# A change to a kernel

A Trainium2 kernel in raw Bass. Each change is traced through the code before it is run; then its result is given, and at the end why.

## The inputs

From the reference program:

~~~python
kernel_name = 'mk_decoder_preln_d1_seqx_r4_b5a06d'
~~~

The reference program's inputs, by name, type and shape:

~~~text
x: float32 [8, 256, 512]
ctx_1024: float32 [8, 256, 256]
fside_BxSx2_0: float32 [8, 256, 2]
L0_attn_wqkv: float32 [1536, 512]
L0_attn_wg: float32 [512, 512]
L0_attn_wo: float32 [512, 512]
L0_attn_gn_weight: float32 [8]
L0_attn_gn_bias: float32 [8]
L0_xattn_Wq: float32 [512, 512]
L0_xattn_Wkv: float32 [256, 1024]
L0_xattn_Wout: float32 [512, 512]
L0_xattn_bout: float32 [512]
L0_ffn_gate_w: float32 [8, 512]
L0_ffn_expert_fc1: float32 [8, 352, 512]
L0_ffn_expert_fc2: float32 [8, 352, 512]
L0_ffn_expert_proj: float32 [8, 512, 352]
L0_ffn_shared_fc1: float32 [1408, 512]
L0_ffn_shared_fc2: float32 [1408, 512]
L0_ffn_shared_proj: float32 [512, 1408]
L0_ffn_shared_gate_w: float32 [1, 512]
~~~

## The kernel

This version passes the check below. Parts that the changes do not touch are left out, as marked.

~~~python
from contextlib import ExitStack
import concourse.bass as bass
import numpy as np
from concourse import mybir
FP32 = mybir.dt.float32
FP32R = mybir.dt.float32r
FP16 = mybir.dt.float16
BF16 = mybir.dt.bfloat16
I32 = mybir.dt.int32
ALU = mybir.AluOpType
ACT = mybir.ActivationFunctionType
AX = mybir.AxisListType
P = 128
B, S, C = 8, 256, 512
# ... lines 15 to 18 left out
RH, RD, ROT = 8, 64, 32
XH, XD, CTXW = 32, 16, 256
CKT = CTXW // P
# ... lines 22 to 25 left out
def matmul3(nc, out, left, right, start, stop):
    (lh, ll), (rh, rl) = left, right
    nc.tensor.matmul(out, ll, rh, start=start, stop=False)
    nc.tensor.matmul(out, lh, rl, start=False, stop=False)
    return nc.tensor.matmul(out, lh, rh, start=False, stop=stop)
class Chain:
    def __init__(self, engine, sem, per=0, turn=0, base=0):
        self.engine, self.sem, self.per, self.turn, self.base, self.n = engine, sem, per, turn, base, 0
    def step(self, instruction):
        instruction.then_inc(self.sem, 1)
        self.n += 1
        self.engine.wait_ge(self.sem, self.turn * self.per + (self.base + self.n))
class First:
    def __init__(self, nc):
        def sb(stack, name, shape, dt=FP32):
            return stack.enter_context(nc.sbuf_tensor("a_first_" + name, shape, dt))
        with ExitStack() as view:
            self.xh, self.xl = (sb(view, k, [P, KT, S], FP32R) for k in ("xh", "xl"))
            self.ch, self.cl = (sb(view, k, [P, CKT, S], FP32R) for k in ("ch", "cl"))
            self.craw = sb(view, "craw", [P, CKT, S])
            ac, hi, bs = sb(view, "ac", [P, 2, 2, S]), sb(view, "hi", [P, 2, 2, S], FP32R), sb(view, "bs", [P, 2, 2, S])
        with ExitStack() as view:
            sb(view, "under_lo", [P, 2 * KT * S + 3 * CKT * S + 2 * 4 * S])
# ... lines 49 to 54 stand in the diff
            at = slice(f % 2 * 8 + e, f % 2 * 8 + 8, 2)
            for which, packed in enumerate(packs):
                sp.dma_start(as_f32(packed[64 * e:64 * e + 3 * XD + 2, 4 * f:4 * f + 4, :]), pack_dram[g, which, :, at, f // 2, :])\
                    .then_inc(self.chunk_in[f], 16)
def retention(nc, X, slots, first, packs, table, x_dram, wa_dram, decay_dram, rot_dram, gn_dram, blk_dram, ident, ident_dram,
              wb_dram, ctx_dram, pos_dram, freq_dram, pack_dram, zero_dram, row_tables):
    TWO_PI = 2.0 * np.pi
    held = []
    with ExitStack() as mem:
        def sb(name, shape, dt=FP32):
            return mem.enter_context(nc.sbuf_tensor("a_" + name, shape, dt))
        def sem(name):
            held.append(nc.alloc_semaphore("a_" + name))
            return held[-1]
        raw = table
        with nc.sbuf_tensor("a_q_hi", [P, 2, 2, S], FP32R) as q_hi:
            pass
        qT, kT = sb("qT", [P, KT, S]), sb("kT", [P, KT, S])
        wh, wl = [slots[k] for k in (0, 3, 6, 8, 2)], [slots[k] for k in (1, 4, 7, 9, 5)]
        qwh, kvh, qwl, kvl = (slots[k] for k in (0, 1, 3, 4))
        decay = sb("decay", [P, RH, 384])
        rot = sb("rot", [P, TB, 2, 2, ROT])
        gn = sb("gn", [P, 2, KT])
# ... lines 78 to 90 left out
        with ExitStack() as view:
            view.enter_context(nc.sbuf_tensor("a_q_under_lo", [P, 4, 2, S], FP32))
            qset.append(view.enter_context(nc.sbuf_tensor("a_q_lo", [P, 2, 2, S], FP32R)))
        ac0, hi0, bs0, lo0 = zip(first.kset, qset)
        xh, xl = sb("xh", [P, KT, S], FP32R), sb("xl", [P, KT, S], FP32R)
        qk = sb("qk", [P, 2, TB, C])
        t1, t2 = (xn[:, t, 0:RH * ROT].rearrange("p (h d) -> p h d", h=RH) for t in range(TB))
        vraw = sb("vraw", [P, TB, C])
        graw = sb("graw", [P, KT, S])
        u = sb("u", [P, KT, S])
        gcn = sb("gcn", [P, 2, KT, S])
        gc, n = gcn[:, 0, :, :], gcn[:, 1, :, :]
        zh, zl = sb("zh", [P, KT, S], FP32R), sb("zl", [P, KT, S], FP32R)
        sd = sb("sd", [P, 2, 2, 384])
        gst, gmv = sb("gst", [P, KT, 6]), sb("gmv", [P, KT, 2])
        gsq, gm = sb("gsq", [P, KT, 1]), sb("gm", [P, KT, 2])
        gvar, ga, gb = sb("gvar", [P, KT]), sb("ga", [P, KT]), sb("gb", [P, KT])
        d, mish = u, n
        y, z = gc, u
        turns = gc[:, 0:1, :].rearrange("p o (k n) -> p (o k) n", k=2)
        def pb(name, shape):
            return mem.enter_context(nc.psum_tensor("a_" + name, shape, FP32))
        tp = pb("tp", [P, KT, S])
# ... lines 114 to 119 stand in the diff
        NPIECE = 6
        x_in = [sem("x_in%d" % k) for k in range(3)]
        x_tile_in = sem("x_tile_in")
        tile_var, tile_rstd, tile_xn, tile_tx, tile_xh, tile_xl = (
            sem("tile_" + k) for k in ("var", "rstd", "xn", "tx", "xh", "xl"))
        ident_in, rot_in, const_in = sem("ident_in"), sem("rot_in"), sem("const_in")
        raw_in = [sem("raw_in%d" % k) for k in range(NPIECE)]
        wh_done, wl_done = sem("wh_done"), sem("wl_done")
        pads = sem("pads_zeroed")
        dve_own = sem("dve_own")
        var_done, rstd_done, gvar_done, gpow_done = sem("var_done"), sem("rstd_done"), sem("gvar_done"), sem("gpow_done")
        xn_done, tx_done, xh_done = sem("xn_done"), sem("tx_done"), sem("xh_done")
        xl_done = sem("xl_done")
        gemm_done, gemm_act = sem("gemm_done"), sem("gemm_act")
        rot_done, rot_added = sem("rot_done"), sem("rot_added")
        tq_done, tk_done, q_done, k_done = sem("tq_done"), sem("tk_done"), sem("q_done"), sem("k_done")
        sc_done, sd_done = sem("sc_done"), sem("sd_done")
        ret_done = sem("ret_done")
        gc_done, u_done, n_done, d_done, mish_done = (sem(k) for k in ("gc_done", "u_done", "n_done", "d_done", "mish_done"))
        gst_done, gmm_done, gmm_read, coef_done = sem("gst_done"), sem("gmm_done"), sem("gmm_read"), sem("coef_done")
        y_done, z_done, zh_done, zl_done = sem("y_done"), sem("z_done"), sem("zh_done"), sem("zl_done")
        wo_done, added = sem("wo_done"), sem("added")
# ... lines 142 to 147 left out
        def _(sp):
# ... lines 149 to 183 left out
            sp.dma_start(first.craw[:, :, :], ctx_dram[0, :, :, :]).then_inc(ctx0_in, 16)
            sp.wait_ge(cl0_done, 1)
            sp.dma_start(first.craw[:, :, :], ctx_dram[1, :, :, :]).then_inc(first.ctx_in, 16)
            for n in range(4):
# ... lines 188 to 194 left out
                if n == 2:
# ... lines 196 to 199 left out
                    first.load_chunk(sp, packs, pack_dram, 0, 0)
            first.load_chunk(sp, packs, pack_dram, 0, 1)
            sp.wait_ge(filled, 32 * SLOTS)
        @block.tensor
        def _(pe):
            def transpose_x(b, first):
                pe.wait_ge(xn_done, b + 1)
                if not first:
# ... lines 208 to 212 left out
            def gemm_chunk(b, c, first, ks=range(KT)):
                if 0 in ks and (not first or c >= 2):
                    if first:
                        pe.wait_ge(gemm_act, c - 1)
                        pe.wait_ge(rot_done, min(c - 1, 4))
                    else:
                        pe.wait_ge(gemm_act, b * 8 + (c - 1 if c >= 2 else 0))
                        pe.wait_ge(rot_done, b * 4 + (min(c - 1, 4) if c >= 2 else 0))
                        if c < 2 and not (isinstance(b, int) and b == 1):
                            pe.wait_ge(added, b * 2 - 2 + c)
                bank = gemm[:, c % 2, :]
                t, w = c % 2, c // 2
                if first and t == 0 and w:
                    pe.wait_ge(wl_done, w + 2)
                if c >= 6:
                    for m in range(2 * (c - 6), 2 * (c - 5)):
                        for k in range(KT):
                            o = k * C + m * P
                            last = matmul3(nc, bank[:, m % 2 * S:(m % 2 + 1) * S], (wh[w][:, o:o + P], wl[w][:, o:o + P]),
# ... lines 232 to 234 left out
                for k in ks:
                    if first and c == 0 and k % 2 == 0:
                        pe.wait_ge(wl_done, k // 2 + 1)
                    o = k * C
                    last = matmul3(nc, bank, (xh[:, k, t * P:(t + 1) * P], xl[:, k, t * P:(t + 1) * P]),
# ... lines 240 to 242 left out
            def scores(b, p, first=False):
                pe.wait_ge(sd_done, b * 4 + p + 1)
                if p == 0:
                    pe.wait_ge(q_done, b + 1)
                    pe.wait_ge(k_done, b + 1)
                    if not first:
# ... lines 249 to 256 left out
            def ret(b, p):
                pe.wait_ge(sd_done, b * 4 + p + 2)
                if p == 0:
                    pe.wait_ge(y_done, b + 1)
                for j, at, cols in ((0, slice(0, S), slice(0, S)), (1, slice(P, S), slice(S, 384))):
                    for e in range(2):
                        h = 2 * p + e
                        last = nc.tensor.matmul(rt[e * RD:(e + 1) * RD, p, at], vraw[:, j, h * RD:(h + 1) * RD],
# ... lines 265 to 310 left out
                for k in range(2):
                    for t in range(TB):
                        last = nc.tensor.transpose(tp[:, g % 2 * 2 + k, t * P:(t + 1) * P], csr[:, k, g * TB + t, :], ident[:, :])
                last.then_inc(tab_mm, 1)
            def first_k(n):
                pe.wait_ge(added, (B - 2) * 2 + 2 + n)
                if n == 0:
                    pe.wait_ge(next_low, 1)
                    pe.wait_ge(cl0_done, 1)
                for r in range(2):
                    for m in range(CKT):
                        o = m * 2 * C + (2 * r + n) * P
                        last = matmul3(nc, gemm[:, n, r * S:(r + 1) * S], (kvh[:, o:o + P], kvl[:, o:o + P]),
                                       (first.ch[:, m, :], first.cl[:, m, :]), m == 0, m == CKT - 1)
                last.then_inc(kq_mm, 1)
            def first_q(n):
                pe.wait_ge(kq_read, n + 1)
                if n == 0:
                    pe.wait_ge(next_low, 2)
                for r in range(2):
                    for m in range(KT):
                        o = m * C + (2 * r + n) * P
# ... lines 333 to 338 stand in the diff
                for p in range(KT):
                    if p == 0:
                        pe.wait_ge(xl_done, b + 2)
                    gemm_chunk(b + 1, p, False, (0, 1))
                    if p + 1 < KT:
                        scores(b, p + 1)
                    gemm_chunk(b + 1, p, False, (2, 3))
                    ret(b, p)
                gemm_chunk(b + 1, 4, False)
                transpose_q(b + 1)
                gemm_chunk(b + 1, 5, False, (0, 1))
                pe.wait_ge(gst_done, b + 1)
                nc.tensor.matmul(sc[:, 0, 0:2 * KT], blk[:, :], gm[:, :, :], start=True, stop=True).then_inc(gmm_done, 1)
                gemm_chunk(b + 1, 5, False, (2, 3))
                transpose_k(b + 1)
                gemm_chunk(b + 1, 6, False)
                transpose_x(b + 2, False)
                gemm_chunk(b + 1, 7, False)
                scores(b + 1, 0)
            def last_body(b):
                output(b - 1)
                for p in range(KT):
                    if p + 1 < KT:
                        scores(b, p + 1)
                    if p < 2:
                        first_k(p)
                    if 1 <= p < 3:
                        turn_table(p - 1)
                    ret(b, p)
                turn_table(2)
                turn_table(3)
                pe.wait_ge(gst_done, b + 1)
                nc.tensor.matmul(sc[:, 0, 0:2 * KT], blk[:, :], gm[:, :, :], start=True, stop=True).then_inc(gmm_done, 1)
                first_q(0)
                turn_table(4)
                turn_table(5)
# ... lines 375 to 380 stand in the diff
                    last = nc.tensor.transpose((tp, rt)[t][:, k, t * P:(t + 1) * P], xn[:, t, k * P:(k + 1) * P], ident[:, :])
                return last
            pe.wait_ge(ident_in, 16)
            pe.wait_ge(tile_xn, 1)
            first_turn(0).then_inc(tile_tx, 1)
            pe.wait_ge(xn_done, 1)
            first_turn(1).then_inc(tx_done, 1)
            pe.wait_ge(tile_xl, 1)
            for c in range(8):
                if c == 1:
                    pe.wait_ge(xl_done, 1)
                gemm_chunk(0, c, True)
                if c == 4:
                    transpose_q(0)
                if c == 5:
                    transpose_k(0)
                if c == 6:
                    transpose_x(1, False)
            scores(0, 0, True)
            pe.wait_ge(wl_done, NPIECE)
            pe.wait_ge(const_in, 48)
            body(0, False)
# ... lines 403 to 407 left out
        def _(dve):
            def tile_at(b, t):
                return X[:, t, :] if isinstance(b, int) and b == B else X[:, b * TB + t, :]
# ... lines 411 to 430 left out
            def first_take(which, n):
# ... lines 432 to 435 left out
                src = gemm[:, n, :].rearrange("p (r s) -> p r s", s=S)
                for k, dst in enumerate((ac0[which], bs0[which])):
                    angle = table[:, k, 0:S].rearrange("p (o s) -> p o s", o=1).to_broadcast([P, 2, S])
                    last = nc.vector.tensor_tensor(dst[:, :, n, :], src, angle, ALU.mult)
                last.then_inc(kq_read, 1)
            def rotate(c, gb, first=False):
                dve.wait_ge(gemm_act, gb * 8 + c + 1)
                if not first or c:
                    dve.wait_ge(rot_added, gb * 4 + c)
                t, which = c % 2, c // 2
                src = gemm[:, c % 2, :].rearrange("p (h d) -> p h d", h=RH)
# ... lines 447 to 449 left out
                nc.vector.tensor_tensor(t1[:, :, :], src[:, :, 0:ROT], cos, ALU.mult)
                nc.vector.tensor_tensor(t2[:, :, 0:H], src[:, :, H:ROT], sin[:, :, 0:H], ALU.mult)
                nc.vector.tensor_tensor(t2[:, :, H:ROT], src[:, :, 0:H], sin[:, :, H:ROT], ALU.mult)\
# ... lines 453 to 479 left out
            def group_stats(b, p, m):
                dve.wait_ge(ret_done, b * 4 + p + 3)
                return nc.vector.bn_stats(out=gst[:, m, :], in_=rt[:, m, :])
# ... lines 483 to 520 left out
            def body(b, lead, base):
                own = Chain(dve, dve_own, 0 if isinstance(b, int) else OWN, b, base)
# ... lines 523 to 552 left out
                dve.wait_ge(y_done, b + 2)
# ... lines 554 to 556 left out
                if isinstance(b, int) and b == B - 2:
# ... lines 558 to 560 left out
            def last_body(b, base):
                own = Chain(dve, dve_own, 0, b, base)
                x_low(B, first.xh, first.xl)
# ... lines 564 to 586 left out
                dve.wait_ge(y_done, b + 2)
# ... lines 588 to 608 left out
            def first_low_x(t, high, done):
                dve.wait_ge(high, 1)
                at = slice(t * P, (t + 1) * P)
                nc.vector.tensor_tensor(xl[:, :, at], (tp, rt)[t][:, :, at], as_f32(xh[:, :, at]), ALU.subtract).then_inc(done, 1)
# ... lines 613 to 653 left out
            assert own.n == FIRST
            steps = body(0, False, FIRST)
            assert steps == FIRST + OWN, steps - FIRST
# ... lines 657 to 661 left out
        def _(act):
            def chunk_out(c, gb):
                act.wait_ge(gemm_done, gb * 8 + c + 1)
                bank = gemm[:, c % 2, :]
                if c < 4:
                    src = bank.rearrange("p (h d) -> p h d", h=RH)[:, :, ROT:RD]
                    dst = qk[:, c // 2, c % 2, :].rearrange("p (h d) -> p h d", h=RH)[:, :, ROT:RD]
                    nc.scalar.copy(dst, src).then_inc(gemm_act, 1)
                elif c < 6:
                    nc.scalar.copy(vraw[:, c - 4, :], bank).then_inc(gemm_act, 1)
                else:
                    g = 2 * (c - 6)
                    nc.scalar.copy(graw[:, g:g + 2, :].rearrange("p m s -> p (m s)"), bank).then_inc(gemm_act, 1)
            def q_out(b):
                act.wait_ge(tq_done, b + 1)
                nc.scalar.copy(qT[:, :, :], tp[:, :, :]).then_inc(q_done, 1)
            def k_out(b):
                act.wait_ge(tk_done, b + 1)
                nc.scalar.copy(kT[:, :, :], tp[:, :, :]).then_inc(k_done, 1)
            def next_high(n):
                act.wait_ge(next_in[n], 16)
                nc.scalar.copy(slots[1 - n], raw[:, n, :]).then_inc(next_done, 1)
            def normed(b):
                act.wait_ge(coef_done, b + 1)
                for m in range(KT):
                    last = nc.scalar.activation(y[:, m, :], rt[:, m, :], ACT.Identity, bias=gb[:, m:m + 1], scale=ga[:, m:m + 1])
                last.then_inc(y_done, 1)
            def first_high(which, n):
                act.wait_ge(summed0, 2 * which + n + 1)
                nc.scalar.copy(hi0[which][:, :, n, :], ac0[which][:, :, n, :]).then_inc(rh0_done, 1)
            def body(b):
                act.wait_ge(tx_done, b + 2)
                nc.scalar.copy(xh[:, :, :], tp[:, :, :]).then_inc(xh_done, 1)
# ... lines 695 to 700 left out
                if isinstance(b, int) and b == B - 2:
# ... lines 702 to 705 left out
                if isinstance(b, int) and b == B - 2:
# ... lines 707 to 711 left out
                for m in (slice(0, 2), slice(2, 4)):
                    nc.scalar.copy(zh[:, m, :], z[:, m, :]).then_inc(zh_done, 1)
                chunk_out(7, b + 1)
            def last_body(b):
                act.wait_ge(tx_done, B + 1)
                nc.scalar.copy(first.xh[:, :, :], tp[:, :, :]).then_inc(xh_done, 1)
                act.wait_ge(ctx0_in, 16)
                nc.scalar.copy(first.ch[:, :, :], first.craw[:, :, :]).then_inc(ch0_done, 1)
# ... lines 720 to 727 left out
                def table_out(a, z):
                    for g in range(a, z):
                        act.wait_ge(tab_mm, g + 1)
                        nc.scalar.copy(table[:, :, g * S:(g + 1) * S], tp[:, g % 2 * 2:g % 2 * 2 + 2, :]).then_inc(tab_read, 1)
# ... lines 732 to 739 left out
                for half, m in enumerate((slice(0, 2), slice(2, 4))):
                    act.wait_ge(z_done, b + 1 + half)
                    nc.scalar.copy(zh[:, m, :], z[:, m, :]).then_inc(zh_done, 1)
# ... lines 743 to 745 left out
            def high_piece(n):
                c, cols = part(n)
                act.wait_ge(raw_in[n], 16)
                nc.scalar.copy(wh[c][:, cols], raw[:, c % 2, cols]).then_inc(wh_done, 1)
            def first_high_x(t, turned, done):
                act.wait_ge(turned, 1)
                at = slice(t * P, (t + 1) * P)
                nc.scalar.copy(xh[:, :, at], (tp, rt)[t][:, :, at]).then_inc(done, 1)
# ... lines 754 to 776 left out
        def _(pool):
# ... lines 778 to 813 left out
            def last_body(b):
                pool.wait_ge(ch0_done, 1)
                nc.gpsimd.tensor_tensor(first.cl[:, :, :], first.craw[:, :, :], as_f32(first.ch[:, :, :]), ALU.subtract).then_inc(cl0_done, 1)
# ... lines 817 to 832 left out
            pool.sem_inc(y_done, 1)
# ... lines 834 to 844 left out
def cross_attention(nc, X, Wa, Wb, first, csT, wb_dram, ctx_dram, bout_dram, pack_dram, ident, held, final, lead, ws_dram, gate_dram, const_dram, tri_dram):
    VW = 32
    HP = XH // 2
    with ExitStack() as mem:
        def sb(name, shape, dt=FP32):
            return mem.enter_context(nc.sbuf_tensor("b_" + name, shape, dt))
        def sem(name):
            return nc.alloc_semaphore("b_" + name)
# ... lines 853 to 856 left out
        ch, cl = sb("ch", [P, CKT, S], FP32R), sb("cl", [P, CKT, S], FP32R)
        xl = sb("xl", [P, KT, S], FP32R)
        craw = sb("craw", [P, CKT, S])
# ... lines 860 to 864 left out
        vn = sb("vn", [P, TB, C])
# ... lines 866 to 869 left out
        hi = sb("hi", [P, 2, 2, S], FP32R)
        bout = sb("bout", [P, C])
        st, mv = sb("st", [P, TB, 6]), sb("mv", [P, TB, 2])
        var, rstd, spare, power = sb("var", [P, TB]), sb("rstd", [P, TB]), sb("spare", [P, 1]), sb("power", [P, 1])
        zero = sb("zero", [P, 1])
        fst, fm = sb("fst", [P, TB, 6]), sb("fm", [P, TB, 2])
        fmean, fvar, frstd = final
        mx = sb("mx", [P, TB, XH])
        nm = sb("nm", [P, TB, P])
        mT = sb("mT", [32, 2, S], FP32R)
        rs = sb("rs", [P, TB * 4])
        raw = sb("raw", [P, 2048])
        def pb(name, shape):
            return mem.enter_context(nc.psum_tensor("b_" + name, shape, FP32))
        rt = pb("rt", [P, 4, 512])
        av = pb("av", [P, 512])
        nat = pb("nat", [P, 512])
        gm = pb("gm", [P, 2, 512])
        raw_in, bout_in, ctx_in = sem("raw_in"), sem("bout_in"), first.ctx_in
        presets, dve_own = sem("presets"), sem("dve_own")
        wh_done, wl_done = sem("wh_done"), sem("wl_done")
        hi_out, lo_out = [sem("hi_out0"), sem("hi_out1")], [sem("lo_out0"), sem("lo_out1")]
# ... lines 892 to 898 stand in the diff
        row_mm, mx_done, nm_done = sem("row_mm"), sem("mx_done"), sem("nm_done")
        mt_mm, mt_done, m_moved = sem("mt_mm"), sem("mt_done"), [sem("m_moved0"), sem("m_moved1")]
        st_mm, e_done, av_done, at_done, nat_done, attn_done = (
            sem(k) for k in ("st_mm", "e_done", "av_done", "at_done", "nat_done", "attn_done"))
        block = mem.enter_context(nc.Block())
        T, LAGS, LAGV = 16, 8, 11
        PLAN = [(32, "w", 1, (0, 1)), (33, "w", 1, (2,)), (34, "w", 1, (3,)), (-14, "k", 0, (0,)), (-13, "k", 0, (1,)),
                (-12, "x", 0, (0,)), (-12, "x", 1, (0,)), (-11, "k", 1, (0, 1)),
                (-10, "q", 0, (0, 1)), (-9, "q", 0, (2,)), (-8, "q", 0, (3,)), (-8, "q", 1, (0,)), (-7, "q", 1, (1,)), (-6, "q", 1, (2, 3)),
                (27, "o", 0, (0,)), (27, "o", 1, (0,)), (-4, "v", 0, (0, 1)), (-3, "v", 1, (0,)), (-2, "v", 1, (1,)),
                (30, "w", 0, (0, 1)), (31, "w", 0, (2, 3))]
        PARTS = {"x": 1, "k": 2, "q": 4, "v": 2, "o": 1, "w": 4}
# ... lines 911 to 916 stand in the diff
        def uses(g, what, n):
            place = [use[1:] for use in ORDER].index((what, n))
            ahead = ORDER[place][0] // T
            total, per = 0, 0
            for m, use in enumerate(ORDER):
                if m % 2 == place % 2:
                    more, done = ahead - use[0] // T + (m <= place), int(use[1] in AHEAD)
                    if isinstance(g, int):
                        total += max(min(g + more, B) - done, 0)
                    else:
                        total, per = total + more - done, per + 1
            return total if isinstance(g, int) else g * per + total
        def due(i, live, step):
            return [d for d in live if i - d * T == step]
        def pairs(i, live, lag):
            return [(d, i - d * T - lag) for d in live if 0 <= i - d * T - lag < HP]
        def quads(i, live, lag):
            return [(d, (i - d * T - lag) // 2) for d in live if 0 <= i - d * T - lag < HP and (i - d * T - lag) % 2 == 0]
        def bodies(engine, run):
            run(-1, (1,))
            run(0, (0, 1))
            run(1, (-1, 0, 1))
            with engine.Fori(2, B - 1) as b:
# ... lines 940 to 943 left out
        def over(engine):
            for what in ("q", "v"):
                engine.wait_ge(gm_read[BANK[what, 1]], uses(B - 1, what, 1))
        def fresh(g):
            return isinstance(g, int) and g <= 0
        def second(g):
            return isinstance(g, int) and g == 1
        @block.sync
        def _(sp):
# ... lines 953 to 963 left out
            def chunk(g, f):
                c = f // 2
                if f % 2 == 0 and not fresh(g):
# ... lines 967 to 970 left out
                if fresh(g) and f == 3:
                    sp.wait_ge(cl_done, 1)
                if fresh(g) and f == 2:
                    sp.wait_ge(first.last_out, 48)
                    for n in range(2):
                        sp.wait_ge(gm_read[BANK["v", n]], uses(0, "v", n))
                if not fresh(g):
                    sp.wait_ge(st_mm, (g - 1) * HP + (4 * f + 4))
                first.load_chunk(sp, (kT, qT), pack_dram, g, f)
# ... lines 980 to 993 left out
            def body(b, live):
                for i in range(T):
                    if isinstance(b, int) and b == B - 1 and i == 1:
                        lead_loads()
                    if isinstance(b, int) and b == 0 and i == 3:
# ... lines 999 to 1002 left out
                    for d in due(i, live, -14):
                        if not (isinstance(b, int) and (b + d + 1 >= B or b + d == 0)):
                            context(b + (d + 1))
                    for n, step in enumerate(SUMS):
                        for d in due(i, live, step + 2):
                            if not fresh(b + d):
                                rotated_out(b + d, n)
                    for f in range(4):
                        for d in due(i, live, 4 * f - 4):
                            if f >= 2 or not fresh(b + d):
# ... lines 1013 to 1017 left out
        def _(pe):
            def rows(g, p):
# ... lines 1020 to 1022 left out
                for t in range(TB):
                    for e in range(2):
                        r = slice(64 * e, 64 * e + 3 * XD + 2)
                        last = nc.tensor.matmul(rt[:, e, t * S:(t + 1) * S], qT[r, p, t * P:(t + 1) * P], kT[r, p, :], start=True, stop=True)
                last.then_inc(row_mm, 1)
            def logits(g, p):
# ... lines 1029 to 1032 left out
                for j in range(TB):
                    for e in range(2):
                        r = slice(64 * e, 64 * e + 3 * XD + 2)
                        last = nc.tensor.matmul(rt[:, 2 + e, j * S:(j + 1) * S], kT[r, p, j * P:(j + 1) * P], qT[r, p, :], start=True, stop=True)
                last.then_inc(st_mm, 1)
            def values(g, q):
                if q == 0:
                    pe.wait_ge(v_read, g + 1)
                if not (fresh(g) and q == 0):
# ... lines 1042 to 1060 left out
            def use(g, what, n, parts):
                bank = BANK[what, n]
                out = gm[:, bank, :]
                a = slice(n % 2 * P, (n % 2 + 1) * P)
                if 0 in parts:
                    earlier = uses(g, what, n) - 1
                    if not (isinstance(earlier, int) and earlier == 0):
                        pe.wait_ge(gm_read[bank], earlier)
# ... lines 1069 to 1073 left out
                elif what == "k":
                    if 0 in parts:
                        pe.wait_ge(cl_done, g)
                    for r in parts:
                        for m in range(CKT):
                            o = m * 2 * C + (2 * r + n) * P
                            last = matmul3(nc, out[:, r * S:(r + 1) * S], (wh[:, 1, o:o + P], wl[:, 1, o:o + P]),
                                           (ch[:, m, :], cl[:, m, :]), m == 0, m == CKT - 1)
                elif what == "q":
                    if n == 0 and 0 in parts:
                        for t in range(TB):
                            pe.wait_ge(gm_read[BANK["x", t]], uses(g, "x", t))
# ... lines 1086 to 1091 left out
                elif what == "v":
                    high, low = (first.ch, first.cl) if fresh(g) else (ch, cl)
                    for m in parts:
                        o = (2 * m + 1) * C
                        last = matmul3(nc, out, (high[:, m, a], low[:, m, a]), (wh[:, 1, o:o + C], wl[:, 1, o:o + C]),
                                       m == 0, m == CKT - 1)
                elif what == "o":
                    if n == 0:
                        pe.wait_ge(attn_done, g * 8 + 9)
                    for m in range(KT):
                        last = nc.tensor.transpose(out[:, m * P:(m + 1) * P], attn[:, n, m * P:(m + 1) * P], ident[:, :])
                else:
                    if 0 in parts:
                        pe.wait_ge(wl_done, 1)
                        pe.wait_ge(gm_read[BANK["o", n]], uses(g, "o", n))
                    for m in parts:
                        last = matmul3(nc, out, (ah[:, m, a], al[:, m, a]), (wh[:, 2, m * C:(m + 1) * C], wl[:, 2, m * C:(m + 1) * C]),
                                       m == 0, m == KT - 1)
                if PARTS[what] - 1 in parts:
                    last.then_inc(gm_mm[bank], 1)
            def lead_turn(t):
                pe.wait_ge(lead.xn_done, t + 1)
                if t < 2:
                    for n in range(2):
                        pe.wait_ge(gm_read[BANK["w", n]], uses(B - 2, "w", n))
                else:
                    pe.wait_ge(lead.xl_done, t - 1)
                for m in range(KT):
                    last = nc.tensor.transpose(gm[:, t % 2, m * P:(m + 1) * P], lead.xn[0][:, t, m * P:(m + 1) * P], ident[:, :])
# ... lines 1121 to 1129 stand in the diff
                        logits(b + d, p)
                    for d, q in quads(i, live, LAGV + 1):
                        turn_values(b + d, q)
                    for k in range(4):
                        for d in due(i, live, 4 * k + 4):
                            turn_maxima(b + d, k)
                        for d in due(i, live, 4 * k + 5):
                            pe.wait_ge(mt_done, (b + d) * 4 + (k + 1))
                    if isinstance(b, int) and b == B and 4 <= i < 8:
                        lead_turn(i - 4)
                    if isinstance(b, int) and b == B and i == 10:
                        pe.wait_ge(lead.xl_done, 4)
                    for d, q in quads(i, live, LAGV):
                        values(b + d, q)
                    for step, what, n, parts in PLAN:
                        for d in due(i, live, step):
                            if not (fresh(b + d) and step < 0):
                                use(b + d, what, n, parts)
            bodies(pe, body)
        @block.vector
        def _(dve):
            def bn_first(g):
# ... lines 1152 to 1165 left out
            def take(g, what, n):
                bank = BANK[what, n]
                src = gm[:, bank, :]
                a = slice(n % 2 * P, (n % 2 + 1) * P)
                if what in ("x", "o"):
                    high, low, done, ahead = (xh, xl, xh_done, 1) if what == "x" else (ah, al, ah_done, 0)
                    dve.wait_ge(done, g * 2 + (n + 1 - 2 * ahead))
                    nc.vector.tensor_tensor(low[:, :, a], src.rearrange("p (m s) -> p m s", s=P), as_f32(high[:, :, a]), ALU.subtract)\
                        .then_inc(gm_read[bank], 1)
                elif what in ("k", "q"):
                    dve.wait_ge(gm_mm[bank], uses(g, what, n))
                    if not (second(g) and what == "k"):
                        dve.wait_ge(lo_out[n], g * 32 + (-32 if what == "k" else -16))
                    for k, dst in enumerate((ac, bs)):
                        angle = csT[:, k, bass.ts(g, S)].rearrange("p (o s) -> p o s", o=1).to_broadcast([P, 2, S])
                        last = nc.vector.tensor_tensor(dst[:, :, n, :], src.rearrange("p (r s) -> p r s", s=S), angle, ALU.mult)
                    last.then_inc(gm_read[bank], 1)
                elif what == "w":
                    dve.wait_ge(gm_mm[bank], uses(g, what, n))
                    dve.wait_ge(bias_added, g + 1)
                    tile = X[:, g * TB + n, :]
                    nc.vector.tensor_tensor(tile, src, tile, ALU.add).then_inc(gm_read[bank], 1)
            def maximum(g, p):
                dve.wait_ge(row_mm, g * HP + (p + 1))
                nc.vector.tensor_reduce(out=mx[:, :, 2 * p:2 * p + 2].rearrange("p t e -> p e t"),
                                        in_=rt[:, 0:2, :].rearrange("p e (t s) -> p e t s", s=S), op=ALU.max, axis=AX.X).then_inc(mx_done, 1)
            def negate(g, k, own):
                dve.wait_ge(mx_done, g * HP + (4 * k + 5))
                part = mx[:, :, 8 * k:8 * k + 8]
                if fresh(g) and k == 0:
# ... lines 1196 to 1201 left out
            def group(g, q, own):
                dve.wait_ge(attn_done, g * 8 + (q + 1))
                dve.wait_ge(nat_done, g * 8 + (q + 1))
                src = nat[:, 0:S].rearrange("p (q d) -> p q d", d=VW)
                own.step(nc.vector.reciprocal(rs[:, :], src[:, :, XD]))
                dst = attn[:, :, 64 * q:64 * q + 64].rearrange("p t (h d) -> p t h d", h=4)
                nc.vector.tensor_tensor(dst, src[:, :, 0:XD].rearrange("p (t h) d -> p t h d", t=TB),
                                        rs[:, :].rearrange("p (t h o) -> p t h o", t=TB, o=1).to_broadcast([P, TB, 4, XD]),
                                        ALU.mult).then_inc(attn_done, 1)
            def final_first(g, own):
                for t in range(TB):
                    dve.wait_ge(gm_read[BANK["w", t]], uses(g, "w", t))
# ... lines 1214 to 1225 left out
            def body(b, live):
                if isinstance(b, int):
# ... lines 1228 to 1230 left out
                for i in range(T):
                    if isinstance(b, int) and b == 0 and i == 10:
                        low_weights()
                    if isinstance(b, int) and b == B:
# ... lines 1235 to 1238 left out
                    for step, what, n in ENDS:
                        for d in due(i, live, step + 1):
                            if not (fresh(b + d) and step < 0):
                                take(b + d, what, n)
                    if isinstance(b, int) and b == 0 and i == 0:
# ... lines 1244 to 1247 left out
                    if isinstance(b, int) and b == 0 and i < TB:
# ... lines 1249 to 1254 left out
                    for d in due(i, live, -16):
                        if not (fresh(b + d) or second(b + d)):
                            bn_first(b + d)
                    for d in due(i, live, -15):
                        if not (fresh(b + d) or second(b + d)):
                            statistics(b + d, own)
                    for t in range(TB):
                        for d in due(i, live, -14 + t):
                            if not (fresh(b + d) or second(b + d)):
                                normalize(b + d, t)
                    if not (isinstance(b, int) and b > B):
# ... lines 1266 to 1269 left out
                if isinstance(b, int):
                    counted["n"] += own.n
                else:
                    assert own.n == PER, own.n
# ... lines 1274 to 1286 left out
                nc.vector.tensor_tensor(wl[:, 2, :], raw[:, :], as_f32(wh[:, 2, :]), ALU.subtract).then_inc(wl_done, 1)
            dve.sem_inc(mx_done, 1)
            bodies(dve, body)
        @block.scalar
        def _(act):
            def take(g, what, n):
                bank = BANK[what, n]
                src = gm[:, bank, :]
                a = slice(n % 2 * P, (n % 2 + 1) * P)
                if what in ("x", "o", "v"):
                    act.wait_ge(gm_mm[bank], uses(g, what, n))
                if what == "x":
                    if n == 0 and not (isinstance(g, int) and g < 3):
                        for t in range(TB):
                            act.wait_ge(gm_mm[BANK["w", t]], uses(g - 3, "w", t))
                    if n == 0 and second(g):
                        act.wait_ge(first.last_out, 48)
                    nc.scalar.copy(xh[:, :, a], src.rearrange("p (m s) -> p m s", s=P)).then_inc(xh_done, 1)
                elif what == "o":
                    if n == 0 and not (isinstance(g, int) and g + 2 >= B):
                        for c in range(2):
                            act.wait_ge(gm_mm[BANK["q", c]], uses(g + 2, "q", c))
                    nc.scalar.copy(ah[:, :, a], src.rearrange("p (m s) -> p m s", s=P)).then_inc(ah_done, 1)
# ... lines 1310 to 1316 stand in the diff
                nc.scalar.copy(ch[:, :, :], landed[:, :, :]).then_inc(ch_done, 1)
            def high_rows(g, n):
                act.wait_ge(summed, g * 4 + (n - 3))
                if not (second(g) and n < 2):
                    act.wait_ge(hi_out[n % 2], g * 64 + (-32 if n >= 2 else -64))
                nc.scalar.copy(hi[:, :, n % 2, :], ac[:, :, n % 2, :]).then_inc(rh_done, 1)
            def maxima_out(g, k):
                act.wait_ge(mt_mm, g * 4 + (k + 1))
                if not (fresh(g) and k < 2):
                    act.wait_ge(m_moved[k % 2], g * 128 + k // 2 * 64)
                nc.scalar.copy(mT[:, k % 2, :], av[0:32, S:2 * S]).then_inc(mt_done, 1)
            def values_out(g, q):
                act.wait_ge(av_done, g * 8 + (q + 3))
                nc.scalar.copy(at[:, q % 2, :], av[:, 0:S]).then_inc(at_done, 1)
            def exponentials(g, p):
                act.wait_ge(st_mm, g * HP + (p + 1))
                if p % 2 == 0:
                    act.wait_ge(av_done, g * 8 + (p // 2 + 1))
                s = p % 4 * 2
                nc.scalar.activation(pf[:, s:s + 2, :], rt[:, 2:4, :], ACT.Exp, scale=XD ** -0.5, bias=zero[:, :]).then_inc(e_done, 1)
            def lead_normal(t):
                if t == 0:
                    act.wait_ge(lead.shift_done, 1)
                nc.scalar.activation(lead.xn[0][:, t, :], X[:, t, :], ACT.Identity, scale=frstd[:, t:t + 1],
                                     bias=lead.shift_by[:, t:t + 1]).then_inc(lead.xn_done, 1)
            def lead_high(t):
                act.wait_ge(lead.tx_done, t + 1)
                nc.scalar.copy(lead.xh[0][:, :, t * P:(t + 1) * P], gm[:, t % 2, :].rearrange("p (m s) -> p m s", s=P))\
                    .then_inc(lead.xh_done, 1)
            def body(b, live):
                for i in range(T):
                    if isinstance(b, int) and b == 0:
                        if i == 9:
                            act.wait_ge(raw_in, 16)
                            nc.scalar.copy(wh[:, 2, :], raw[:, :]).then_inc(wh_done, 1)
# ... lines 1352 to 1354 left out
                    if isinstance(b, int) and b == B:
# ... lines 1356 to 1359 left out
                        if i == 0:
                            act.wait_ge(lead.const_in, 48)
                            nc.scalar.copy(lead.gwh[:, :, :], lead.graw[:, :, :]).then_inc(lead.gwh_done, 1)
                    for step, what, n in ENDS:
                        for d in due(i, live, step + 1):
                            if not (fresh(b + d) and step < 0):
                                take(b + d, what, n)
                    for d in due(i, live, -16):
                        if not fresh(b + d):
# ... lines 1369 to 1371 left out
                    for n, step in enumerate(SUMS):
                        for d in due(i, live, step + 1):
                            if not fresh(b + d):
# ... lines 1375 to 1383 left out
        def _(pool):
# ... lines 1385 to 1391 left out
            def low_context(g):
                pool.wait_ge(ch_done, g)
                landed = first.craw if second(g) else craw
                nc.gpsimd.tensor_tensor(cl[:, :, :], landed[:, :, :], as_f32(ch[:, :, :]), ALU.subtract).then_inc(cl_done, 1)
            def sum_rows(g, n):
                use = ROTATED[n]
                pool.wait_ge(gm_read[BANK[use]], uses(g, *use))
# ... lines 1399 to 1405 left out
            def copy_values(g):
                for t in range(TB):
                    pool.wait_ge(gm_read[BANK["v", t]], uses(g, "v", t))
                if not fresh(g):
                    pool.wait_ge(av_done, g * 8 + 2)
                nc.gpsimd.tensor_tensor(vp[:, :, 0:XD], vn[:, :, :].rearrange("p t (h d) -> p (t h) d", d=XD),
                                        zero[:, :].rearrange("p (a b) -> p a b", b=1).to_broadcast([P, TB * XH, XD]), ALU.add).then_inc(v_read, 1)
            def add_bias(g):
                if not fresh(g):
# ... lines 1415 to 1426 left out
            def body(b, live):
                for i in range(T):
                    if isinstance(b, int) and b == B and i == 0:
# ... lines 1430 to 1435 left out
                    if isinstance(b, int) and b == 0 and i == 6:
                        pool.wait_ge(first.last_out, 48)
# ... lines 1438 to 1440 left out
                    if isinstance(b, int) and b == 0 and i == 0:
                        root(1)
                    for d in due(i, live, -16):
                        if not fresh(b + d):
                            low_context(b + d)
                    for d in due(i, live, -15):
                        if not (fresh(b + d) or second(b + d)):
                            root(b + d)
                    if not (isinstance(b, int) and b > B):
                        for d in due(i, live, 47):
                            final_root(b + d)
                    for n, step in enumerate(SUMS):
                        for d in due(i, live, step + 1):
                            if not fresh(b + d):
                                low_rows(b + d, n)
                        for d in due(i, live, step):
                            if not fresh(b + d):
# ... lines 1458 to 1470 left out
class Lead:
    def __init__(self, nc):
# ... lines 1473 to 1488 left out
        with ExitStack() as view:
            sb(view, "first", [P, NT, C])
# ... lines 1491 to 1497 left out
        self.raw_in = [nc.alloc_semaphore("c_raw_in%d" % k) for k in range(3)]
        (self.const_in, self.high_done, self.w_done, self.gwh_done, self.gwl_done, self.shift_done, self.xn_done,
         self.tx_done, self.xh_done, self.xl_done) = (
            nc.alloc_semaphore("c_" + k) for k in ("const_in", "high_done", "w_done", "gwh_done", "gwl_done", "shift_done", "xn_done",
                                                   "tx_done", "xh_done", "xl_done"))
def feed_forward(nc, X, final, row_tables, lead, ws_dram, we_dram, ident, out_dram):
# ... lines 1504 to 1515 left out
    with ExitStack() as mem:
# ... lines 1517 to 1520 left out
        def sem(name):
            return nc.alloc_semaphore("c_" + name)
# ... lines 1523 to 1569 left out
        with ExitStack() as view:
            rt = pb("rt", [P, 4, P], view)
# ... lines 1572 to 1713 left out
        def _(dve):
# ... lines 1715 to 1727 left out
            def router_logits(g):
                dve.wait_ge(rt_done, g + 1)
                nc.vector.tensor_copy(L[:, 4 * g:4 * g + 4, :], rt[:, :, 0:16]).then_inc(L_done, 1)
# ... lines 1731 to 1741 left out
            def pick(out, values):
                own.step(nc.vector.tensor_reduce(out=top[:, :], in_=values, op=ALU.max, axis=AX.X))
                own.step(nc.vector.tensor_tensor(hit[:, :, :], values, wide(top[:, :]), ALU.is_equal))
# ... lines 1745 to 1910 left out
        def _(act):
# ... lines 1912 to 1917 left out
            def high_x(a, b):
                for t in range(a, b):
                    act.wait_ge(tx_done, t + 1)
                    nc.scalar.copy(xh[t // 4][:, :, t % 4 * P:(t % 4 + 1) * P], tp[:, t % 2, :].rearrange("p (m s) -> p m s", s=P)).then_inc(xh_done, 1)
            def logits_out(g):
# ... lines 1923 to 1925 left out
                nc.scalar.copy(lg[:, :], rl[:, :]).then_inc(lg_done, 1)
# ... lines 1927 to 1933 left out
            def high(n):
# ... lines 1935 to 1937 left out
                nc.scalar.copy(hh[:, n % 3, :], s[:, n % 2, :]).then_inc(hh_done, 1)
            def high_xT(n):
# ... lines 1940 to 1942 left out
                nc.scalar.copy(xTh[:, n % 2, :], ex[:, :]).then_inc(xTh_done, 1)
# ... lines 1944 to 1948 left out
            def high_hT(n):
# ... lines 1950 to 1952 left out
                nc.scalar.copy(hTh[:, n % 2, :], eh[:, 0:384]).then_inc(hTh_done, 1)
            def product_out(n):
# ... lines 1955 to 1957 left out
                nc.scalar.copy(ye[:, n % 3, :], ey[:, n % 2, :]).then_inc(ye_done, 1)
# ... lines 1959 to 1977 left out
            def pair_high(p):
# ... lines 1979 to 1984 left out
                nc.scalar.copy(held_high(p), held_raw(pair(p))).then_inc(ph_done, 1)
# ... lines 1986 to 2008 left out
        def _(pe):
# ... lines 2010 to 2026 left out
            def transpose_logits(g):
# ... lines 2028 to 2030 left out
                for k in range(4):
                    last = nc.tensor.transpose(rt[:, k, :], lg[:, k * P:(k + 1) * P], ident[:, :])
# ... lines 2033 to 2214 left out
def layout_attention(i):
# ... lines 2216 to 2219 left out
    ctx = i["ctx_1024"].reshape(B, S, CKT, P).transpose(0, 3, 2, 1)
# ... lines 2221 to 2225 left out
def decoder_layer(nc, ins, out_dram):
    with ExitStack() as mem:
# ... lines 2228 to 2233 left out
        with ExitStack() as attn:
            table = attn.enter_context(nc.sbuf_tensor("table", [P, 2, NT * P], FP32))
            Wa = attn.enter_context(nc.sbuf_tensor("weights_a", [P, 6, 2048], FP32R))
            first = First(nc)
# ... lines 2238 to 2240 left out
            held = retention(nc, X, slots, first, packs, table, ins["x"], ins["a_w"], ins["a_decay"], ins["a_rot"], ins["a_gn"], ins["a_blk"], ident, ins["ident"],
                             ins["b_w"], ins["b_ctx"], ins["b_pos"], ins["b_freq"], pack, ins["b_ctx"][B, :, :, :].rearrange("p k s -> p (k s)"), tables)
            cross_attention(nc, X, Wa, Wb, first, table, ins["b_w"], ins["b_ctx"], ins["b_bout"], pack, ident, held, final, lead, ins["c_ws"], ins["c_gate"], ins["c_const"], ins["c_tri"])
# ... lines 2244 to 2259 left out
~~~

## The check

Each version is built for the chip and then run in the instruction-level simulator with its race detector on. The run must end, and the outputs must be finite and agree with the reference within bounds. A version can fail by a data race, a semaphore race, a deadlock, NaN or inf, wrong values, a read of memory that it has not written, or a refusal by the build. The simulator fills memory that was never written with NaN and refuses most reads of bytes that still belong to an earlier tile.

## Change 1, to the kernel above

~~~diff
--- before.py
+++ after.py
@@ -49,6 +49,7 @@
             lo = sb(view, "lo", [P, 2, 2, S], FP32R)
         self.kset = [ac, hi, bs, lo]
         self.chunk_in = [nc.alloc_semaphore("b_chunk_in%d" % f) for f in range(4)]
+        self.gm_mm = [nc.alloc_semaphore("b_gm_mm%d" % k) for k in range(2)]
         self.ctx_in, self.last_out = nc.alloc_semaphore("b_ctx_in"), nc.alloc_semaphore("b_last_out")
     def load_chunk(self, sp, packs, pack_dram, g, f):
         for e in range(2):
@@ -114,6 +115,7 @@
         gemm = pb("gemm", [P, 2, C])
         sc = pb("sc", [P, 2, 512])
         rt = pb("rt", [P, KT, S])
+        first.values = [rt[:, 2 * (1 - n):2 * (1 - n) + 2, :].rearrange("p m s -> p (m s)") for n in range(2)]
         ctx0_in, ch0_done, cl0_done = sem("ctx0_in"), sem("ch0_done"), sem("cl0_done")
         next_low, kq_mm, kq_read = sem("next_low"), sem("kq_mm"), sem("kq_read")
         summed0, rh0_done, rl0_done, out0 = sem("summed0"), sem("rh0_done"), sem("rl0_done"), [sem("out0%d" % n) for n in range(2)] + [first.last_out]
@@ -333,6 +335,16 @@
                         last = matmul3(nc, gemm[:, n, r * S:(r + 1) * S], (qwh[:, o:o + P], qwl[:, o:o + P]),
                                        (first.xh[:, m, :], first.xl[:, m, :]), m == 0, m == KT - 1)
                 last.then_inc(kq_mm, 1)
+            def first_v(n):
+                bank = 1 - n
+                if n == 0:
+                    pe.wait_ge(y_done, B + 1)
+                for m in range(CKT):
+                    o = (2 * m + 1) * C
+                    last = matmul3(nc, first.values[n],
+                                   (first.ch[:, m, n * P:(n + 1) * P], first.cl[:, m, n * P:(n + 1) * P]),
+                                   (kvh[:, o:o + C], kvl[:, o:o + C]), m == 0, m == CKT - 1)
+                last.then_inc(first.gm_mm[bank], 1)
             def body(b, lead):
                 if lead:
                     output(b - 1)
@@ -375,6 +387,8 @@
                 first_q(1)
                 turn_table(6)
                 turn_table(7)
+                first_v(0)
+                first_v(1)
                 last_output(b)
             def first_turn(t):
                 for k in range(KT):
@@ -892,7 +906,7 @@
         ready, chunk_in = sem("ready"), first.chunk_in
         var_done, rstd_done, xn_done = sem("var_done"), sem("rstd_done"), sem("xn_done")
         ch_done, cl_done, fvar_done, frstd_done = sem("ch_done"), sem("cl_done"), sem("fvar_done"), sem("frstd_done")
-        gm_mm, gm_read = [sem("gm_mm0"), sem("gm_mm1")], [sem("gm_read0"), sem("gm_read1")]
+        gm_mm, gm_read = first.gm_mm, [sem("gm_read0"), sem("gm_read1")]
         xh_done, ah_done = sem("xh_done"), sem("ah_done")
         summed, rh_done, rl_done = sem("summed"), sem("rh_done"), sem("rl_done")
         v_read, bias_added = sem("v_read"), sem("bias_added")
@@ -911,6 +925,7 @@
         ORDER = [use[:3] for use in PLAN if 0 in use[3]]
         ENDS = [use[:3] for use in PLAN if PARTS[use[1]] - 1 in use[3]]
         BANK = {use[1:]: n % 2 for n, use in enumerate(ORDER)}
+        assert all(BANK["v", n] == 1 - n for n in range(2))
         AHEAD = ("x", "k", "q")
         ROTATED = (("k", 0), ("k", 1), ("q", 0), ("q", 1))
         SUMS = (-12, -10, -7, -5)
@@ -1121,9 +1136,6 @@
                 last.then_inc(lead.tx_done, 1)
             def body(b, live):
                 for i in range(T):
-                    if isinstance(b, int) and b == 0 and i == 0:
-                        for n in range(2):
-                            use(0, "v", n, (0, 1))
                     for d, p in pairs(i, live, 0):
                         rows(b + d, p)
                     for d, p in pairs(i, live, LAGS):
@@ -1310,7 +1322,7 @@
                 elif what == "v":
                     if not fresh(g):
                         act.wait_ge(v_read, g)
-                    nc.scalar.copy(vn[:, n, :], src).then_inc(gm_read[bank], 1)
+                    nc.scalar.copy(vn[:, n, :], first.values[n] if fresh(g) else src).then_inc(gm_read[bank], 1)
             def high_context(g):
                 act.wait_ge(ctx_in, g * 16)
                 landed = first.craw if second(g) else craw
~~~

### Trace

1. Hunks in order.
 - `First`: two semaphores `b_gm_mm0/1` are allocated here as `self.gm_mm`.
 - `retention`: `first.values[n]` names half of the PSUM tensor `rt`; n=0 is `rt[:, 2:4, :]`, n=1 is `rt[:, 0:2, :]`, each viewed as [P, 512].
 - New `first_v(n)` on the tensor engine: waits `y_done`, reads `first.ch`, `first.cl`, `kvh`, `kvl`, writes `first.values[n]`, increments `first.gm_mm[1 - n]`.
 - `last_body` of PE: two calls between `turn_table(7)` and `last_output(b)`.
 - `cross_attention`: `gm_mm` becomes `first.gm_mm`; an assert on `BANK["v", n]` is added.
 - PE `body`: the `use(0, "v", n, (0, 1))` calls at b=0, i=0 are removed.
 - ACT `take`: for `fresh(g)` the source is `first.values[n]`.

2. Banks. `tp` is 4*256*4 = 4096 B, two banks; `gemm`, `sc` and `rt` take two each, so in allocation order `rt` is banks 6 and 7. In the second phase `rt` [P,4,512] takes 0-3, `av` 4, `nat` 5, `gm` 6 and 7. So `values[0]` is bank 7, which is `gm[:, 1]`, and `values[1]` is bank 6, which is `gm[:, 0]`. Each view is 512 fp32, exactly one 2 KiB bank, and (m s) merges because m steps S.

3. Does the assert hold? `ORDER` keeps the uses whose parts include 0: w1 0, k0 1, x0 2, x1 3, k1 4, q0 5, q1 6, o0 7, o1 8, v0 9, v1 10, w0 11. `BANK["v",0]` = 1 and `BANK["v",1]` = 0, so the assert passes, and `bank = 1 - n` increments the semaphore that ACT waits on.

4. Is `rt` free when `first_v(0)` writes it? `pool.sem_inc(y_done, 1)` gives 1 and each `normed(b)` adds 1, so `y_done` reaches B+1 = 9 after `normed(7)`, the last reader of `rt`. The increment is on the last of four activations, and ScalarE is a strict FIFO. DVE's `bn_stats` on `rt` comes earlier: PE itself has waited `gst_done` at b+1 in the same body. The `ret` matmuls are earlier on PE, where matmuls complete in program order. No bank collision follows on banks 6 and 7.

5. Can the wait hang? `normed(7)` needs `coef_done`, from `gmm_done`, which PE issues before `first_q(0)`. ACT may also sit in `table_out` or `first_high`, but all `turn_table` and `first_q` matmuls precede `first_v` on PE. Only `last_output` follows, and its operand z derives from y, so nothing ahead of `normed(7)` can reasonably need it. DVE's own `dve.wait_ge(y_done, b + 2)` shows that 9 is reached. No cycle appears.

6. Operands. `first.ch` and `first.cl` are ordered by `first_k(0)`'s `cl0_done` wait, earlier on PE; cl's producer waits `ch0_done`. `kvh` is slots[1], filled whole by `next_high(0)`. `kvl` is slots[4]; `first_k` waits `next_low` 1 and `first_q` waits 2. The lines that write it are left out. The V columns are `o = (2*m+1)*C`: 512..1023 and 1536..2047, inside 2048. The removed `use` read the same columns through `wh[:, 1]`, `wl[:, 1]`, with the same operand order. m=0 starts each bank with start=True and m=1 stops it, so the accumulation bits are reset per bank, as the Trainium skill's PSUM page requires. FP32R operands in SBUF and fp32 output in PSUM are legal.

7. Counts. `uses(0,"v",0)`: k0, x1, q0 give 1-1 = 0 each, o0 and w0 clamp to 0, v0 gives 1; total 1. `uses(0,"v",1)` is likewise 1. ACT waits `gm_mm[1] >= 1` and `gm_mm[0] >= 1`, and each receives one from `first_v`. The removed calls gave exactly one each, so later thresholds do not shift.

8. Can a later matmul overwrite the product before ACT reads it? The first negative-step use with g=1 on bank 1 is k0 at b=0, i=2. `uses(1,"k",0)` = k0 1 + v0 1 = 2, so `earlier` = 1 and PE waits `gm_read[1] >= 1`, the ACT copy. On bank 0, x0 at i=4: x0 1 + v1 1 = 2, so it waits `gm_read[0] >= 1`. At b=-1 every negative-step use is fresh and skipped. The same waits keep any second increment of `gm_mm` behind ACT's read, so no semaphore race.

9. Does `last_output(b)` write `rt`? Its body is among the lines left out. The printed `gemm`/`added` pairing in `gemm_chunk` and `first_k` points to `gemm` as the output place; the printed lines show no further write to `rt`.

10. Reading through the old name: bytes are written as `a_rt` and read as `a_rt`, since `first.values` is a view of it. No `gm` write falls between, by step 8. Reading `gm` instead would meet another tensor's bytes; the conditional avoids that. Handles used after their scope closes are already present in `first.ch` and `first.craw`. `src` is still formed for g=0, but not read.

11. Overwriting of ch and cl: chunk f=2 of g=0 waits `gm_read[BANK["v", n]]`, and that copy follows the matmuls through `gm_mm`. The wait still orders these reads.

12. Lost ordering: formerly `gm_mm` came after `last_output` on PE; now it comes before. ACT's write of `vn` could then precede PE's reads of z buffers if `vn` shares their bytes and the two blocks had no barrier. The closing lines 834 to 844 are left out; the printed second block also starts with unguarded work, such as `dve.sem_inc(mx_done, 1)` and `root(1)`, which suggests a join between blocks. This remains the residual doubt, not a shown fault.

13. Semaphore total: two are allocated earlier, none added, under the same names. Neither is in `held`.

14. Weighing: the riskiest access is ACT's copy from the retired `rt` view across the phase boundary. It is closed by the equal bank mapping, the `gm_mm` wait at 1, and PE's `gm_read` waits before `gm` is reused. The unseen `last_output` and block end are the remaining risks. The forecast is a pass.

Verdict before the run: it passes the check (chance of passing: 77 in 100).

### Result

The version passed the check.

## Why change 1 passed

A near version read memory that it had not written, or went out of bounds:

~~~text
RuntimeError: Attempt to read data for psum tensor b_gm (id: 8) accessed memory that's potentially conflicting with
  - a_rt (line 113, 
~~~

From that version to this one:

~~~diff
--- before.py
+++ after.py
@@ -116,4 +116,5 @@
         sc = pb("sc", [P, 2, 512])
         rt = pb("rt", [P, KT, S])
+        first.values = [rt[:, 2 * (1 - n):2 * (1 - n) + 2, :].rearrange("p m s -> p (m s)") for n in range(2)]
         ctx0_in, ch0_done, cl0_done = sem("ctx0_in"), sem("ch0_done"), sem("cl0_done")
         next_low, kq_mm, kq_read = sem("next_low"), sem("kq_mm"), sem("kq_read")
@@ -341,5 +342,5 @@
                 for m in range(CKT):
                     o = (2 * m + 1) * C
-                    last = matmul3(nc, rt[:, 2 * bank:2 * bank + 2, :].rearrange("p m s -> p (m s)"),
+                    last = matmul3(nc, first.values[n],
                                    (first.ch[:, m, n * P:(n + 1) * P], first.cl[:, m, n * P:(n + 1) * P]),
                                    (kvh[:, o:o + C], kvl[:, o:o + C]), m == 0, m == CKT - 1)
@@ -1322,5 +1323,5 @@
                     if not fresh(g):
                         act.wait_ge(v_read, g)
-                    nc.scalar.copy(vn[:, n, :], src).then_inc(gm_read[bank], 1)
+                    nc.scalar.copy(vn[:, n, :], first.values[n] if fresh(g) else src).then_inc(gm_read[bank], 1)
             def high_context(g):
                 act.wait_ge(ctx_in, g * 16)
~~~

The move was most likely to break where a product written in the first phase is read in the second. `first_v` writes PSUM tensor `rt`, while ACT's `src` is `gm[:, bank, :]`. Counted from the printed allocations, `values[0]` and `gm[:, 1]` are one bank, and `values[1]` and `gm[:, 0]` another. Equal addresses did not satisfy the checker. The near version copied from `src`, and its message says a read of `b_gm` is potentially conflicting with `a_rt`. The matmul's differing lines name the same bytes, so the decisive line is `first.values[n] if fresh(g) else src`: it reads the bytes under the name that wrote them. The check's rule decides this: most reads of bytes that still belong to an earlier tile are refused, and ACT's copy from `src` was one of them.

Timing holds through counts. `y_done` reaches 1 + 8 = 9 = B + 1 after the last `normed`, so `rt` is free. `uses(0, "v", n)` is 1 for both n, and `first_v` gives each `gm_mm` one increment. The first reuses, k0 and x0 of g=1, have `uses` 2 and wait `gm_read` at 1, so the product is not overwritten before ACT's copy. The assert keeps increment, bank and wait paired. The near version's values on a chip: not run.

The trace in hindsight. Step 10 decided it: "Reading `gm` instead would meet another tensor's bytes", which is what the near version's message reports; steps 3, 7 and 8 recount correctly. Step 5's "nothing ahead of `normed(7)` can reasonably need it", step 9 on `last_output`, and step 12's join between blocks rested on left-out lines or a guess, as did `root(1)` being "unguarded", since its body is not printed. Step 6 left the writer of `kvl` open. The pass settles that no hang, race or overwrite arose from these in the simulator; it does not show which unseen line prevents them.

To carry over. When a PSUM product is moved into an earlier phase and consumed in a later one, check that the reader uses the tensor that was written, not a later tensor at the same address, and that the reuse waits still count the moved increment.
